# A change to a kernel

A Trainium2 kernel in raw Bass. Each change is traced through the code before it is run; then its result is given, and at the end why.

## The inputs

From the reference program:

~~~python
kernel_name = 'mk_adaln_d2_jaxref_r8_9ef1ff'
~~~

The reference program's inputs, by name, type and shape:

~~~text
L0_attn_x: float32 [2, 1024, 128]
L0_attn_Wq: float32 [128, 128]
L0_attn_bq: float32 [128]
L0_attn_Wl: float32 [128, 32]
L0_attn_bl: float32 [32]
L0_attn_Wk: float32 [32, 128]
L0_attn_bk: float32 [128]
L0_attn_Wv: float32 [32, 128]
L0_attn_bv: float32 [128]
L0_attn_Wo: float32 [128, 128]
L0_attn_bo: float32 [128]
L0_ffn_router_w: float32 [8, 128]
L0_ffn_w1_w: float32 [8, 512, 128]
L0_ffn_w1_b: float32 [8, 512]
L0_ffn_w2_w: float32 [8, 128, 512]
L0_ffn_w2_b: float32 [8, 128]
L0_ffn_wg_w: float32 [8, 512, 128]
L0_ffn_wg_b: float32 [8, 512]
L0_c: float32 [2, 128]
L0_wmod: float32 [128, 768]
L1_attn_Wq: float32 [128, 128]
L1_attn_bq: float32 [128]
L1_attn_Wk: float32 [128, 128]
L1_attn_bk: float32 [128]
L1_attn_Wv: float32 [128, 128]
L1_attn_bv: float32 [128]
L1_attn_Wo: float32 [128, 128]
L1_attn_bo: float32 [128]
L1_ffn_shared_w1: float32 [512, 128]
L1_ffn_shared_w2: float32 [128, 512]
L1_ffn_experts_w1: float32 [8, 512, 128]
L1_ffn_experts_w2: float32 [8, 128, 512]
L1_ffn_gate_w: float32 [8, 128]
L1_c: float32 [2, 128]
L1_wmod: float32 [128, 768]
~~~

## The kernel

This version passes the check below. Parts that the changes do not touch are left out, as marked.

~~~python
from contextlib import ExitStack
import numpy as np
import concourse.bass as bass
from concourse import mybir
F32 = mybir.dt.float32
BF16 = mybir.dt.bfloat16
ALU = mybir.AluOpType
ACT = mybir.ActivationFunctionType
AX = mybir.AxisListType
P = 128
B, S = 2, 1024
T = B * S
NT = T // P
BT = S // P
HEADS, DH = 16, 8
HG = 4
GB = HEADS // HG
NG = B * GB
LAT = 32
E, FF = 8, 512
FC = FF // P
HALF = 512
NH = T // HALF
PIECES = 3
KR = PIECES * PIECES * DH
KM = KR + PIECES
SCALE = float(DH) ** -0.5
EPS_LN = 1e-5
EPS_NORM = 1e-6
BIG = 1e30
C_ID, C_BLOCK, C_SEL, C_IOTA = 0, 128, 256, 384
C_END = C_IOTA + BT * E
(V_BQ0, V_BK0, V_BL0, V_BQ1, V_CT) = (0, 1, 2, 3, 4)
V_EPS = V_CT + 2 * B
V_END = V_EPS + 1
R_BV0, R_BKV1, R_BO1 = 0, 128, 384
R_END = 512
(A_WQ0, A_WL0, A_RT0, A_WQ1, A_WKV1, A_WO1, A_RT1) = (0, 128, 160, 168, 296, 552, 680)
A_END = 688
W0_W = 3 * FF + 2 * FC
W1_W = 2 * FF
def build(nc, x_in, consts_in, vecs_in, rows_in, attnw_in, lowrank_in, wo0_in, wmod_in, w2b_in, exp0_in,
          shared1_in, exp1_in, out):
    q_scr = nc.dram_tensor("q_pieces", [NG, KM, HG * S], BF16, kind="Internal").ap()
    k_scr = nc.dram_tensor("k_pieces", [NG, KM, HG * S], BF16, kind="Internal").ap()
    with ExitStack() as ctx:
        def sb(name, shape, dt=F32):
            return ctx.enter_context(nc.sbuf_tensor(name, shape, dt))
        def ps(name, shape):
            return ctx.enter_context(nc.psum_tensor(name, shape, F32))
        def sem(name):
            return ctx.enter_context(nc.semaphore(name))
        SAB = [ps("bank01", [P, 2 * HALF]), ps("bank23", [P, 2 * HALF])]
        B4, B5, B6, B7 = (ps(f"bank{i}", [P, HALF]) for i in (4, 5, 6, 7))
        consts = sb("consts", [P, C_END])
        ident = consts[:, C_ID:C_ID + P]
        block_mask = consts[:, C_BLOCK:C_BLOCK + P]
        den_sel = consts[:, C_SEL:C_SEL + P]
        iota = consts[:, C_IOTA:C_IOTA + BT * E].rearrange("p (t e) -> p t e", e=E)
        vecs = sb("vecs", [P, V_END])
        rows = sb("rows", [P, R_END])
        attnw = sb("attnw", [P, A_END])
        lowrank = sb("lowrank", [LAT, 2 * P])
        wo0 = sb("wo0", [P, GB, P])
        wo0g = sb("wo0g", [P, B, GB, P])
        wo1g = sb("wo1g", [P, B, P])
        bo1g = sb("bo1g", [P, B, P])
        wmod = sb("wmod", [P, 2, 6 * P])
        w2b = sb("w2b", [E, P])
        silu_c = sb("silu_c", [P, 2 * B])
        silu_cb = sb("silu_cb", [P, 2 * B, P])
        modc = sb("modc", [P, 2, 6, B])
        gmod = sb("gmod", [P, 2, 2, B, P])
        X = sb("X", [P, NT, P])
        hT = sb("hT", [P, T])
        XN = sb("XN", [P, BT, P])
        GT = sb("GT", [P, E + 1, NT])
        stats = sb("stats", [P, BT, 6])
        mv = sb("mv", [P, BT, 2])
        sd = sb("sd", [P, BT])
        rstd = sb("rstd", [P, BT])
        latT = sb("latT", [LAT, S])
        V_all = sb("V_all", [P, NG, BT, HG, DH])
        Vg = sb("Vg", [P, 2, BT, HG, 32])
        Kb = sb("Kb", [P, 2, HG * S], BF16)
        Qb = sb("Qb", [P, 2, HG * S], BF16)
        PV_sb = sb("PV_sb", [P, 2, HALF])
        den_r = sb("den_r", [P, HALF])
        mx = sb("mx", [P, 2, HG * BT])
        mneg = sb("mneg", [HG * BT, P])
        mres = sb("mres", [HG * BT, P])
        m3 = sb("m3", [HG * BT, 2, PIECES, P], BF16)
# ... lines 93 to 99 left out
        pieces = R1[:, 4 * S:10 * S].bitcast(BF16).rearrange("p (b n j t) -> p b n j t", b=B, n=2, j=PIECES)
        At = R1[:, 0:NG * S].rearrange("p (g t) -> p g t", g=NG)
        ZQ, TQ, QF, OT = (R1[:, i * S:(i + 1) * S] for i in range(4))
        TK = R1[:, 4 * S:5 * S].rearrange("p (i d) -> p i d", i=BT)
        KF = R1[:, 5 * S:6 * S].rearrange("p (i d) -> p i d", i=BT)
        NRM = R1[:, 6 * S:7 * S]
        KVW = 2 * P + 4
        KVt = R1[:, 7 * S:7 * S + BT * KVW].rearrange("p (i d) -> p i d", i=BT)
        KVB = R1[:, 9 * S + 512:9 * S + 512 + 2 * P]
        R2 = sb("R2", [P, 8192])
        PR = R2[:, :].rearrange("p (n h t) -> p n h t", n=4, h=HG)
        H = R2[:, 0:2 * FC * HALF].rearrange("p (n f t) -> p n f t", n=2, f=FC)
        Y = R2[:, 2 * FC * HALF:2 * FC * HALF + 2 * HALF].rearrange("p (n t) -> p n t", n=2)
        ACC = R2[:, 5120:5120 + NT * P].rearrange("p (i d) -> p i d", d=P)
        gsign = R2[:, 5120:5120 + 2 * 2 * B * P]
        zero_one = R2[:, 0:4096].bitcast(BF16).rearrange("p (n t) -> p n t", n=2)
        s_x, s_small, s_wts = sem("x_loaded"), sem("small_loaded"), sem("wts_loaded")
        s_w = [sem("expert_even_loaded"), sem("expert_odd_loaded")]
        s_wsh = sem("shared_loaded")
        s_dve, s_act, s_pool = sem("dve_chain"), sem("act_chain"), sem("pool_chain")
        s_silu, s_scb, s_modmm, s_mod = sem("silu_c_ready"), sem("silu_cb_ready"), sem("mod_products"), sem("mod_ready")
        s_var, s_sd, s_xn, s_tr, s_ht = (sem(n) for n in ("var_ready", "sd_ready", "xn_ready", "xn_turned", "ht_ready"))
        s_lat, s_latsb, s_qmm, s_kmm, s_vmm = (sem(n) for n in ("lat_mm", "lat_ready", "q_mm", "k_mm", "v_mm"))
        s_qk, s_v, s_pc = sem("qk_evacuated"), sem("v_ready"), sem("pieces_ready")
        s_zo, s_scr = sem("zero_one_ready"), sem("pieces_stored")
        s_scr2 = [sem("max_rows_even_stored"), sem("max_rows_odd_stored")]
        s_kq = [sem("kq_even_loaded"), sem("kq_odd_loaded")]
        s_mm, s_mred, s_mtr, s_mev, s_m3, s_m3c = (sem(n) for n in ("max_scores", "max_taken", "max_turned", "max_evac", "max_split", "max_split_chain"))
        s_kqm = [sem("max_kq_even_loaded"), sem("max_kq_odd_loaded")]
        s_vz, s_vg = sem("vg_padding_ready"), sem("vg_ready")
        s_st, s_ex, s_pv, s_pve, s_den, s_denr, s_at = (sem(n) for n in (
            "scores_ready", "probs_ready", "pv_done", "pv_evacuated", "den_spread", "den_recip", "attn_normed"))
        s_wog, s_wo, s_res = sem("wo_scaled"), sem("wo_done"), sem("mixture_added")
        s_lg, s_gx, s_ge, s_gate, s_gtr, s_gts, s_b2 = (sem(n) for n in (
            "logits_ready", "gate_exp_in", "gate_exp_out", "gates_ready", "gates_turned", "gates_t_ready", "bias2_ready"))
        s_acc0 = sem("acc_started")
        s_gm = [sem(f"gate_mm{i}") for i in range(2)]
        s_um = sem("up_mm")
        s_y = [sem(f"act_out{i}") for i in range(2)]
        s_h = sem("hidden_ready")
        s_o = [sem(f"down_mm{i}") for i in range(2)]
# ... lines 141 to 144 left out
        SMALL = 5
        WTS = 3
        ATT_UNITS = 2 * BT
        block = ctx.enter_context(nc.Block())
        @block.sync
        def _(sp):
            sp.dma_start(vecs[:, :], vecs_in).then_inc(s_small, 16)
            sp.dma_start(wmod[:, :, :], wmod_in).then_inc(s_small, 16)
            sp.dma_start(consts[:, :], consts_in).then_inc(s_small, 16)
            sp.dma_start(rows[:, :], rows_in).then_inc(s_small, 16)
            sp.dma_start(w2b[:, :], w2b_in).then_inc(s_small, 16)
# ... lines 156 to 163 left out
            sp.wait_ge(s_zo, 2)
            sp.dma_start(q_scr[:, KR:KM, :], zero_one[0:NG * PIECES, 0, :]).then_inc(s_scr, 16)
            sp.dma_start(k_scr[:, KR:KM, :], zero_one[0:NG * PIECES, 1, :]).then_inc(s_scr, 16)
            for b in range(B):
                for n, scr in enumerate((q_scr, k_scr)):
                    sp.wait_ge(s_pc, 2 * b + n + 1)
                    for piece in range(PIECES):
                        for rep in range(PIECES):
                            r = (rep * PIECES + piece if n == 0 else piece * PIECES + rep) * DH
                            sp.dma_start(scr[b * GB:(b + 1) * GB, r:r + DH, :].rearrange("g d (h t) -> g (d h) t", h=HG),
                                         pieces[:, b, n, piece, :]).then_inc(s_scr, 16)
            stores = 2 + B * 2 * PIECES * PIECES
            sp.wait_ge(s_scr, 16 * stores)
            for k in range(2):
                sp.dma_start(Kb[0:KR, k, :], k_scr[k, 0:KR, :]).then_inc(s_kqm[k], 16)
                sp.dma_start(Qb[0:KR, k, :], q_scr[k, 0:KR, :]).then_inc(s_kqm[k], 16)
            with sp.Fori(1, NG // 2) as i:
                for k in range(2):
                    sp.wait_ge(s_mm, (i * 2 + (k - 1)) * (HG * BT))
                    sp.dma_start(Kb[0:KR, k, :], k_scr[bass.ds(i * 2 + k, 1), 0:KR, :].rearrange("g r t -> (g r) t")).then_inc(s_kqm[k], 16)
                    sp.dma_start(Qb[0:KR, k, :], q_scr[bass.ds(i * 2 + k, 1), 0:KR, :].rearrange("g r t -> (g r) t")).then_inc(s_kqm[k], 16)
            for k in range(2):
                sp.wait_ge(s_scr2[k], 16 * (NG // 2 + 1))
            sp.wait_ge(s_mm, NG * HG * BT)
            for k in range(2):
                sp.dma_start(Kb[0:KM, k, :], k_scr[k, :, :]).then_inc(s_kq[k], 16)
                sp.dma_start(Qb[0:KM, k, :], q_scr[k, :, :]).then_inc(s_kq[k], 16)
            with sp.Fori(1, NG // 2) as i:
                for k in range(2):
                    sp.wait_ge(s_st, (i * 2 + (k - 1)) * (2 * ATT_UNITS))
                    sp.dma_start(Kb[0:KM, k, :], k_scr[bass.ds(i * 2 + k, 1), :, :].rearrange("g r t -> (g r) t")).then_inc(s_kq[k], 16)
                    sp.dma_start(Qb[0:KM, k, :], q_scr[bass.ds(i * 2 + k, 1), :, :].rearrange("g r t -> (g r) t")).then_inc(s_kq[k], 16)
            with sp.Fori(1, E // 2) as i:
                for k in range(2):
                    sp.wait_ge(s_o[0], (i * 2 + (k - 1)) * NH + 2)
                    sp.dma_start(Wb[k][:, :], exp0_in[bass.ds(i * 2 + k, 1)].rearrange("e p w -> (e p) w")).then_inc(s_w[k], 16)
            for k in range(2):
                sp.wait_ge(s_o[0], (E - 1 + k) * NH + 2)
                sp.dma_start(Wb[k][:, 0:W1_W], exp1_in[k]).then_inc(s_w[k], 16)
            with sp.Fori(1, E // 2) as i:
                for k in range(2):
                    sp.wait_ge(s_o[1], (i * 2 + k) * NH + 2)
                    sp.dma_start(Wb[k][:, 0:W1_W], exp1_in[bass.ds(i * 2 + k, 1)].rearrange("e p w -> (e p) w")).then_inc(s_w[k], 16)
            for b in range(B):
                sp.wait_ge(s_res, B + b + 1)
# ... lines 209 to 211 left out
        def _(pool):
            pool.memset(zero_one[0:NG * PIECES, 0, :], 0.0).then_inc(s_zo, 1)
            pool.memset(zero_one[0:NG * PIECES, 1, :], 1.0).then_inc(s_zo, 1)
            pool.memset(Vg[:, :, :, :, :], 0.0).then_inc(s_vz, 1)
            pool.wait_ge(s_vz, 1)
            pool.memset(Vg[:, :, :, :, DH:DH + 1], 1.0).then_inc(s_vz, 1)
            pool.wait_ge(s_vz, 2)
            pool.wait_ge(s_v, B * 2)
            pool.sem_inc(s_pv, 4)
            for k in range(2):
                pool.tensor_copy(Vg[:, k, :, :, 0:DH], V_all[:, k, :, :, :]).then_inc(s_vg, 1)
            with pool.Fori(1, NG // 2) as i:
                for k in range(2):
                    pool.wait_ge(s_pv, (i * 2 + (k - 1)) * ATT_UNITS + 4)
                    pool.tensor_copy(Vg[:, k, :, :, 0:DH],
                                     V_all[:, bass.ds(i * 2 + k, 1), :, :, :].rearrange("p g i h d -> p (g i) h d")).then_inc(s_vg, 1)
        @block.scalar
        def _(act):
            act.wait_ge(s_small, 16 * SMALL)
            act.activation(silu_c[:, :], vecs[:, V_CT:V_EPS], ACT.Silu).then_inc(s_silu, 1)
            def spread(v):
                act.wait_ge(s_var, v + 1)
                act.activation(sd[:, :], mv[:, :, 1], ACT.Sqrt, bias=vecs[:, V_EPS:V_END]).then_inc(s_sd, 1)
            for b in range(B):
                spread(b)
                for half in range(2):
                    act.wait_ge(s_lat, 2 * b + half + 1)
                    if b and not half:
                        act.wait_ge(s_vmm, 2)
                    act.activation(latT[:, half * HALF:(half + 1) * HALF], (B4, B5)[half][0:LAT, :], ACT.Identity,
                                   bias=vecs[0:LAT, V_BL0:V_BL0 + 1]).then_inc(s_latsb, 1)
            for k in range(2):
                act.sem_inc(s_scr2[k], 16)
            with act.Fori(0, NG // 2) as i:
                for k in range(2):
                    act.wait_ge(s_m3, i * 2 + k + 1)
                    act.dma_start(q_scr[bass.ds(i * 2 + k, 1), KR:KM, :].rearrange("g r (x t) -> (g x) r t", t=P),
                                  m3[:, k, :, :]).then_inc(s_scr2[k], 16)
            act.sem_inc(s_ex, 2)
            with act.Fori(0, NG // 2) as i:
                for v in range(2 * ATT_UNITS):
                    n = i * (2 * ATT_UNITS) + v
                    for pair in range(2):
                        act.wait_ge(s_st, n * 2 + (pair + 1))
                        act.wait_ge(s_pv, n + 1)
                        act.activation(PR[:, v % 4, 2 * pair:2 * pair + 2, :], SAB[pair][:, :].rearrange("p (h t) -> p h t", h=2),
                                       ACT.Exp, scale=SCALE).then_inc(s_ex, 1)
            def gate_exp(layer, b):
                j = layer * B + b
                act.wait_ge(s_gx, j + 1)
                if layer == 0:
                    act.activation(gate_w[:, 1], gate_w[:, 0], ACT.Exp).then_inc(s_ge, 1)
                else:
                    act.activation(gate_s[:, 5], gate_s[:, 4], ACT.Exp).then_inc(s_ge, 1)
            def hidden(layer, base, buf, v):
                wb = Wsh if buf == 2 else Wb[buf]
                for f in range(FC):
                    act.wait_ge(s_gm[layer], base * FC + (v * FC + f + 1))
                    if layer == 0:
                        act.wait_ge(s_h, base * FC + (v * FC + f + 1))
                        act.activation(Y[:, f % 2, :], SAB[0][:, (f % 2) * HALF:(f % 2 + 1) * HALF], ACT.Gelu,
                                       bias=wb[:, 3 * FF + f:3 * FF + f + 1]).then_inc(s_y[0], 1)
                    else:
                        if f == 0:
# ... lines 276 to 303 left out
        def _(dve):
            count = [0]
            def link(ins):
                count[0] += 1
                ins.then_inc(s_dve, 1)
                dve.wait_ge(s_dve, count[0])
            tt, ts, stt, copy = dve.tensor_tensor, dve.tensor_scalar, dve.scalar_tensor_tensor, dve.tensor_copy
            dve.wait_ge(s_silu, 1)
            copy(silu_cb[:, :, :], silu_c[:, :].unsqueeze(2).to_broadcast([P, 2 * B, P])).then_inc(s_scb, 1)
            dve.wait_ge(s_modmm, 1)
            link(copy(modc[:, :, :, :], B4[:, 0:2 * 6 * B].rearrange("p (l c b) -> p l c b", l=2, c=6)))
# ... lines 315 to 320 left out
            link(stt(out=gm, in0=gm, scalar=-1.0, in1=gm, op0=ALU.mult, op1=ALU.max))
            stt(out=gm, in0=gm, scalar=0.25, in1=gsign, op0=ALU.max, op1=ALU.mult).then_inc(s_mod, 1)
            dve.wait_ge(s_mod, 1)
            dve.wait_ge(s_wts, 16 * WTS)
            for b in range(B):
                tt(wo0g[:, b], wo0[:, :, :], gmod[:, 0, 0, b, :].unsqueeze(1).to_broadcast([P, GB, P]), ALU.mult).then_inc(s_wog, 1)
                tt(wo1g[:, b], attnw[:, A_WO1:A_WO1 + P], gmod[:, 1, 0, b, :], ALU.mult).then_inc(s_wog, 1)
                link(tt(bo1g[:, b], rows[:, R_BO1:R_BO1 + P], gmod[:, 1, 0, b, :], ALU.mult))
            def layer_norm(v):
# ... lines 330 to 352 left out
            for b in range(B):
                layer_norm(b)
                dve.wait_ge(s_qmm, b + 1)
                ts(qk32[:, b, 0, :], SAB[0][:, :], vecs[:, V_BQ0:V_BQ0 + 1], None, ALU.add).then_inc(s_qk, 1)
                dve.wait_ge(s_kmm, b + 1)
                ts(qk32[:, b, 1, :], SAB[1][:, :], vecs[:, V_BK0:V_BK0 + 1], None, ALU.add).then_inc(s_qk, 1)
                for half in range(2):
                    dve.wait_ge(s_vmm, 2 * b + half + 1)
                    for i in range(BT // 2):
                        last = tt(V_all[:, b * GB:(b + 1) * GB, half * BT // 2 + i, :, :],
                                  (B4, B5)[half][:, i * P:(i + 1) * P].rearrange("p (g h d) -> p g h d", g=GB, h=HG),
                                  rows[:, R_BV0:R_BV0 + P].rearrange("p (g h d) -> p g h d", g=GB, h=HG), ALU.add)
                    last.then_inc(s_v, 1)
                for n in range(2):
                    dve.wait_ge(s_qk, 2 * b + n + 1)
                    z = qk32[:, b, n, :]
                    link(copy(pieces[:, b, n, 0, :], z))
                    link(tt(z, z, pieces[:, b, n, 0, :], ALU.subtract))
                    link(copy(pieces[:, b, n, 1, :], z))
                    link(tt(z, z, pieces[:, b, n, 1, :], ALU.subtract))
                    copy(pieces[:, b, n, 2, :], z).then_inc(s_pc, 1)
            dve.sem_inc(s_mred, 2)
            with dve.Fori(0, NG // 2) as i:
                for k in range(2):
                    g = i * 2 + k
                    for item in range(HG * BT):
                        dve.wait_ge(s_mm, g * (HG * BT) + (item + 1))
                        dve.tensor_reduce(mx[:, k, item:item + 1], SAB[item % 2][:, :], AX.X, ALU.max).then_inc(s_mred, 1)
                    dve.wait_ge(s_mtr, g + 1)
                    ts(mneg[:, :], B4[0:HG * BT, 0:P], -1.0, None, ALU.mult).then_inc(s_m3c, 1)
                    dve.wait_ge(s_m3c, g * 5 + 1)
                    dve.wait_ge(s_scr2[k], i * 16 + 16)
                    copy(m3[:, k, 0, :], mneg[:, :]).then_inc(s_m3c, 1)
                    dve.wait_ge(s_m3c, g * 5 + 2)
                    tt(mneg[:, :], mneg[:, :], m3[:, k, 0, :], ALU.subtract).then_inc(s_m3c, 1)
                    dve.wait_ge(s_m3c, g * 5 + 3)
                    copy(m3[:, k, 1, :], mneg[:, :]).then_inc(s_m3c, 1)
                    dve.wait_ge(s_m3c, g * 5 + 4)
                    tt(mneg[:, :], mneg[:, :], m3[:, k, 1, :], ALU.subtract).then_inc(s_m3c, 1)
                    dve.wait_ge(s_m3c, g * 5 + 5)
                    copy(m3[:, k, 2, :], mneg[:, :]).then_inc(s_m3, 1)
            dve.sem_inc(s_pve, 2)
            dve.sem_inc(s_denr, 1)
            with dve.Fori(0, NG // 2) as i:
                for k in range(2):
                    g = i * 2 + k
                    for qh in range(2):
                        r = g * 2 + qh
                        dve.wait_ge(s_pv, r * BT + (BT + 4))
                        copy(PV_sb[:, qh, :], (B4, B5)[qh][:, :]).then_inc(s_pve, 1)
                        dve.wait_ge(s_den, r + 1)
                        dve.reciprocal(den_r[:, :], B6[:, :]).then_inc(s_denr, 1)
                        dve.wait_ge(s_denr, r + 2)
                        tt(At[:, bass.ds(g, 1), qh * HALF:(qh + 1) * HALF].rearrange("p g t -> p (g t)"),
                           PV_sb[:, qh, :], den_r[:, :], ALU.mult).then_inc(s_at, 1)
            def residual(j, banks, bias=None):
                b = j % B
                dve.wait_ge(s_wo, j + 1)
                for half in range(2):
                    x = X[:, b * BT + half * BT // 2:b * BT + (half + 1) * BT // 2, :]
                    last = tt(x, x, banks[half].rearrange("p (i d) -> p i d", d=P), ALU.add)
                if bias is not None:
                    link(last)
                    x = X[:, b * BT:(b + 1) * BT, :]
                    last = tt(x, x, bias.unsqueeze(1).to_broadcast([P, BT, P]), ALU.add)
                link(last)
            residual(0, (B4[:, :], B5[:, :]))
            residual(1, (SAB[1][:, 0:HALF], SAB[1][:, HALF:2 * HALF]))
            def wide(col):
                return col.unsqueeze(2).to_broadcast([P, BT, E])
            def gates(layer, b):
# ... lines 424 to 428 left out
                if layer == 0:
                    link(dve.tensor_reduce(s[0], logits, AX.X, ALU.max))
                    tt(w[0], logits, wide(s[0]), ALU.subtract).then_inc(s_gx, 1)
                    dve.wait_ge(s_ge, j + 1)
                    link(dve.tensor_reduce(s[1], w[1], AX.X, ALU.add))
# ... lines 434 to 449 left out
                if layer == 1:
                    tt(s[4], s[7], s[3], ALU.subtract).then_inc(s_gx, 1)
                    dve.wait_ge(s_ge, j + 1)
                    link(ts(s[0], s[5], 1.0, None, ALU.add))
# ... lines 454 to 458 left out
                tt(GT[:, layer:layer + E, b * BT:(b + 1) * BT].rearrange("p e t -> p t e"), w[9], w[10],
                   ALU.add).then_inc(s_gate, 1)
                dve.wait_ge(s_gate, j + 1)
            def hidden(base, buf, v):
                wb = Wb[buf]
                dve.wait_ge(s_o[0], base + (v + 1))
                for f in range(FC):
                    n = base * FC + (v * FC + f + 1)
                    dve.wait_ge(s_um, n)
                    dve.wait_ge(s_y[0], n + 2)
                    stt(out=H[:, v % 2, f, :], in0=SAB[1][:, (f % 2) * HALF:(f % 2 + 1) * HALF],
                        scalar=wb[:, 3 * FF + FC + f:3 * FF + FC + f + 1], in1=Y[:, f % 2, :],
                        op0=ALU.add, op1=ALU.mult).then_inc(s_h, 1)
            def accumulate(layer, base, e, v):
                dve.wait_ge(s_o[layer], base + (v + 3))
                n = v % NH
                for t in range(HALF // P):
                    i = n * (HALF // P) + t
                    gate = (GT[:, e, i:i + 1] if isinstance(e, int) else
                            GT[:, bass.ds(e, 1), i:i + 1].rearrange("p e t -> p (e t)"))
                    last = stt(out=ACC[:, i, :], in0=(B4, B5)[v % 2][:, t * P:(t + 1) * P],
                               scalar=gate, in1=ACC[:, i, :], op0=ALU.mult, op1=ALU.add)
                last.then_inc(s_ac[layer], 1)
            def add_mixture(layer):
                for b in range(B):
                    a, x = ACC[:, b * BT:(b + 1) * BT, :], X[:, b * BT:(b + 1) * BT, :]
                    link(tt(a, a, gmod[:, layer, 1, b, :].unsqueeze(1).to_broadcast([P, BT, P]), ALU.mult))
                    tt(x, x, a, ALU.add).then_inc(s_res, 1)
                    dve.wait_ge(s_res, layer * B + b + 1)
            for b in range(B):
                layer_norm(B + b)
            for b in range(B):
                gates(0, b)
                dve.wait_ge(s_gtr, b + 1)
                copy(gT[:, :], SAB[1][0:E, :]).then_inc(s_gts, 1)
                dve.wait_ge(s_b2, b + 1)
                for half in range(2):
# ... lines 496 to 509 left out
            for b in range(B):
# ... lines 511 to 514 left out
                link(ts(ZQ, SAB[0][:, :], vecs[:, V_BQ1:V_BQ1 + 1], None, ALU.add))
                ts(TQ, ZQ, 0.0, None, ALU.min).then_inc(s_tq, 1)
                dve.wait_ge(s_kv1, b + 1)
                for src, i0, ni in ((SAB[1], 0, 4), (B4, 4, 2), (B5, 6, 2)):
                    last = tt(KVt[:, i0:i0 + ni, 0:2 * P], src[:, :].rearrange("p (i d) -> p i d", d=2 * P),
                              rows[:, R_BKV1:R_BKV1 + 2 * P].unsqueeze(1).to_broadcast([P, ni, 2 * P]), ALU.add)
                link(last)
                ts(TK, KVt[:, :, 0:P], 0.0, None, ALU.min).then_inc(s_tq, 1)
                dve.wait_ge(s_eq, 2 * b + 1)
                stt(out=QF, in0=ZQ, scalar=0.0, in1=TQ, op0=ALU.max, op1=ALU.add).then_inc(s_qf, 1)
                dve.wait_ge(s_eq, 2 * b + 2)
                stt(out=KF, in0=KVt[:, :, 0:P], scalar=0.0, in1=TK, op0=ALU.max, op1=ALU.add).then_inc(s_kf, 1)
                dve.wait_ge(s_kvm, b + 1)
                tt(KVB[:, 0:P], B6[:, 0:P], block_mask, ALU.mult)
                ts(KVB[:, P:2 * P], block_mask, B6[:, P:P + 1], None, ALU.mult).then_inc(s_kvb, 1)
                dve.wait_ge(s_nn, b + 1)
                link(ts(NRM, SAB[1][:, :], EPS_NORM, None, ALU.max))
                link(dve.reciprocal(NRM, NRM))
                tt(OT, SAB[0][:, :], NRM, ALU.mult).then_inc(s_ot, 1)
                residual(B + b, (B4[:, :], B5[:, :]), bo1g[:, b, :])
            for b in range(B):
# ... lines 536 to 549 left out
        def _(pe):
# ... lines 551 to 553 left out
            for l in range(2):
                for c in range(6):
                    o = (l * 6 + c) * B
                    mm(B4[:, o:o + B], wmod[:, l, c * P:(c + 1) * P], silu_c[:, l * B:(l + 1) * B], start=True, stop=True)
            pe.wait_ge(s_scb, 1)
            for l in range(2):
                for kind in range(2):
                    for b in range(B):
                        o = ((l * 2 + kind) * B + b) * P
                        last = mm(SAB[0][:, o:o + P], silu_cb[:, l * B + b, :], wmod[:, l, (3 * kind + 2) * P:(3 * kind + 3) * P],
                                  start=True, stop=True)
            last.then_inc(s_modmm, 1)
            def turn(v):
                pe.wait_ge(s_xn, v + 1)
                if v:
                    pe.wait_ge(s_ht, v)
                for i in range(BT):
                    last = pe.transpose((B6, B7)[i // 4][:, (i % 4) * P:(i % 4 + 1) * P], XN[:, i, :], ident)
                last.then_inc(s_tr, 1)
                pe.wait_ge(s_ht, v + 1)
            pe.wait_ge(s_wts, 16 * WTS)
            pe.wait_ge(s_mod, 1)
            for b in range(B):
                turn(b)
                if b:
                    pe.wait_ge(s_v, 2 * b)
                for half in range(2):
                    h = hT[:, b * S + half * HALF:b * S + (half + 1) * HALF]
                    mm((B4, B5)[half][0:LAT, :], attnw[:, A_WL0:A_WL0 + LAT], h, start=True, stop=True).then_inc(s_lat, 1)
                if b:
                    pe.wait_ge(s_qk, 2 * b)
                for half in range(2):
                    h = hT[:, b * S + half * HALF:b * S + (half + 1) * HALF]
                    last = mm(SAB[0][:, half * HALF:(half + 1) * HALF], attnw[:, A_WQ0:A_WQ0 + P], h, start=True, stop=True)
                last.then_inc(s_qmm, 1)
                pe.wait_ge(s_latsb, 2 * b + 2)
                for half in range(2):
                    last = mm(SAB[1][:, half * HALF:(half + 1) * HALF], lowrank[:, 0:P],
                              latT[:, half * HALF:(half + 1) * HALF], start=True, stop=True)
                last.then_inc(s_kmm, 1)
                for half in range(2):
                    for i in range(BT // 2):
                        t = half * BT // 2 + i
                        last = mm((B4, B5)[half][:, i * P:(i + 1) * P], latT[:, t * P:(t + 1) * P], lowrank[:, P:2 * P],
                                  start=True, stop=True)
                    last.then_inc(s_vmm, 1)
            pe.wait_ge(s_qk, 2 * B)
            pe.wait_ge(s_v, 2 * B)
            with pe.Fori(0, NG // 2) as i:
                for k in range(2):
                    g = i * 2 + k
                    pe.wait_ge(s_kqm[k], i * 32 + 32)
                    for item in range(HG * BT):
                        h, qt = divmod(item, BT)
                        pe.wait_ge(s_mred, g * (HG * BT) + (item + 1))
                        for half in range(2):
                            last = mm(SAB[item % 2][:, half * HALF:(half + 1) * HALF],
                                      Qb[0:KR, k, h * S + qt * P:h * S + (qt + 1) * P],
                                      Kb[0:KR, k, h * S + half * HALF:h * S + (half + 1) * HALF], start=True, stop=True)
                        last.then_inc(s_mm, 1)
                    pe.wait_ge(s_mred, g * (HG * BT) + (HG * BT + 2))
                    pe.transpose(B4[0:HG * BT, 0:P], mx[:, k, :], ident).then_inc(s_mtr, 1)
            with pe.Fori(0, NG // 2) as i:
                def spread_den(r):
                    pe.wait_ge(s_pve, i * 4 + (r + 3))
                    pe.wait_ge(s_denr, i * 4 + (r + 1))
                    mm(B6[:, :], den_sel, PV_sb[:, r % 2, :], start=True, stop=True).then_inc(s_den, 1)
                for v in range(2 * ATT_UNITS + 1):
                    if v < 2 * ATT_UNITS:
                        k, qh, kt = v // ATT_UNITS, v // BT % 2, v % BT
                        if v % ATT_UNITS == 0:
                            pe.wait_ge(s_kq[k], i * 32 + 32)
                        for pair in range(2):
                            pe.wait_ge(s_ex, i * (4 * ATT_UNITS) + (2 * v + pair + 1))
                            for h in (2 * pair, 2 * pair + 1):
                                last = mm(SAB[pair][:, (h % 2) * HALF:(h % 2 + 1) * HALF],
                                          Kb[0:KM, k, h * S + kt * P:h * S + (kt + 1) * P],
                                          Qb[0:KM, k, h * S + qh * HALF:h * S + (qh + 1) * HALF], start=True, stop=True)
# ... lines 632 to 656 left out
            def router(layer, b):
                for t in range(BT):
                    o = b * HALF + t * E
                    c = (A_RT0, A_RT1)[layer]
                    last = mm(SAB[0][:, o:o + E], hT[:, (b * BT + t) * P:(b * BT + t + 1) * P], attnw[:, c:c + E],
                              start=True, stop=True)
                last.then_inc(s_lg, 1)
# ... lines 664 to 680 left out
            def up(layer, base, buf, v, f):
                wb = Wsh if buf == 2 else Wb[buf]
                h = hT[:, (v % NH) * HALF:(v % NH + 1) * HALF]
                n = base * FC + (v * FC + f + 1)
                pe.wait_ge(s_y[layer], n)
                mm(SAB[0][:, (f % 2) * HALF:(f % 2 + 1) * HALF], wb[:, f * P:(f + 1) * P], h,
                   start=True, stop=True).then_inc(s_gm[layer], 1)
                if layer == 0:
                    pe.wait_ge(s_h, n)
                    mm(SAB[1][:, (f % 2) * HALF:(f % 2 + 1) * HALF], wb[:, FF + f * P:FF + (f + 1) * P], h,
                       start=True, stop=True).then_inc(s_um, 1)
            def down(layer, base, buf, v, t):
                wb = Wsh if buf == 2 else Wb[buf]
                w0 = (2 * FF, FF)[layer]
                if t == 0:
                    pe.wait_ge((s_h, s_y[1])[layer], base * FC + (v * FC + FC + 2))
                    pe.wait_ge(s_ac[layer], base + (v + 1))
                for f in range(FC):
                    last = mm((B4, B5)[v % 2][:, t * P:(t + 1) * P], H[:, v % 2, f, t * P:(t + 1) * P],
                              wb[:, w0 + f * P:w0 + (f + 1) * P], start=(f == 0), stop=(f == FC - 1))
                if t == HALF // P - 1:
                    last.then_inc(s_o[layer], 1)
            def experts(layer, base, bufs, first_wait):
                n = len(bufs) * NH
                for v in range(n + 1):
                    if v < n and v % NH == 0:
                        first_wait(bufs[v // NH])
                    for j in range(FC):
                        if v < n:
                            up(layer, base, bufs[v // NH], v, j)
                        if v:
                            down(layer, base, bufs[(v - 1) // NH], v - 1, j)
# ... lines 713 to 752 left out
            experts(1, 0, (2,), lambda k: pe.wait_ge(s_wsh, 16))
            with pe.Fori(0, E // 2) as i:
                experts(1, i * (2 * NH) + NH, (0, 1), lambda k: pe.wait_ge(s_w[k], i * 16 + (E // 2 + 1) * 16))
def kernel(**inputs):
    import concourse.bacc as bacc
    from concourse.bass_utils import run_bass_kernel_spmd
    a = {k: np.asarray(v) for k, v in inputs.items()}
    f32 = np.float32
    consts = np.zeros((P, C_END), f32)
    consts[:, C_ID:C_ID + P] = np.eye(P)
    consts[:, C_BLOCK:C_BLOCK + P] = np.kron(np.eye(HEADS), np.ones((DH, DH)))
    for h in range(HG):
        consts[32 * h + DH, C_SEL + 32 * h:C_SEL + 32 * h + 32] = 1
    consts[:, C_IOTA:] = np.tile(np.arange(E), BT)
    def turned(w):
        return w.reshape(w.shape[:-1] + (GB, HG, DH)).swapaxes(-1, -2).reshape(w.shape)
    vecs = np.zeros((P, V_END), f32)
    vecs[:, V_BQ0] = turned(a["L0_attn_bq"])
    vecs[:, V_BK0] = turned(a["L0_attn_bk"])
    vecs[0:LAT, V_BL0] = a["L0_attn_bl"]
    vecs[:, V_BQ1] = a["L1_attn_bq"]
    vecs[:, V_CT:V_CT + B] = a["L0_c"].T
    vecs[:, V_CT + B:V_CT + 2 * B] = a["L1_c"].T
    vecs[:, V_EPS] = EPS_LN
    rows = np.concatenate([a["L0_attn_bv"], a["L1_attn_bk"], a["L1_attn_bv"], a["L1_attn_bo"]])
    rows = np.ascontiguousarray(np.broadcast_to(rows, (P, R_END)))
    attnw = np.concatenate([turned(a["L0_attn_Wq"]), a["L0_attn_Wl"], a["L0_ffn_router_w"].T, a["L1_attn_Wq"],
                            a["L1_attn_Wk"], a["L1_attn_Wv"], a["L1_attn_Wo"], a["L1_ffn_gate_w"].T], axis=1)
    lowrank = np.concatenate([turned(a["L0_attn_Wk"]), a["L0_attn_Wv"]], axis=1)
# ... lines 782 to 787 left out
    def up(w):
        return w.transpose(0, 2, 1)
    def down(w):
        return w.transpose(0, 2, 1).reshape(-1, FC, P, P).transpose(0, 2, 1, 3).reshape(-1, P, FF)
    def bias(w):
        return w.reshape(-1, FC, P).transpose(0, 2, 1)
    exp0 = np.concatenate([up(a["L0_ffn_wg_w"]), up(a["L0_ffn_w1_w"]), down(a["L0_ffn_w2_w"]),
# ... lines 795 to 799 left out
    for name, x in (("x", a["L0_attn_x"]), ("consts", consts), ("vecs", vecs), ("rows", rows), ("attnw", attnw),
# ... lines 801 to 803 left out
        args.append(nc.dram_tensor(name + "_dram", x.shape, mybir.dt.from_np(x.dtype), kind="ExternalInput").ap())
    out = nc.dram_tensor("out_dram", (B, S, P), F32, kind="ExternalOutput").ap()
# ... lines 806 to 809 left out
~~~

## The check

Each version is built for the chip and then run in the instruction-level simulator with its race detector on. The run must end, and the outputs must be finite and agree with the reference within bounds. A version can fail by a data race, a semaphore race, a deadlock, NaN or inf, wrong values, a read of memory that it has not written, or a refusal by the build. The simulator fills memory that was never written with NaN and refuses most reads of bytes that still belong to an earlier tile.

## Change 1, to the kernel above

~~~diff
--- before.py
+++ after.py
@@ -28,8 +28,10 @@
 EPS_LN = 1e-5
 EPS_NORM = 1e-6
 BIG = 1e30
+SAFE_SCORE = 60.0
 C_ID, C_BLOCK, C_SEL, C_IOTA = 0, 128, 256, 384
-C_END = C_IOTA + BT * E
+C_HEAD = C_IOTA + BT * E
+C_END = C_HEAD + HEADS
 (V_BQ0, V_BK0, V_BL0, V_BQ1, V_CT) = (0, 1, 2, 3, 4)
 V_EPS = V_CT + 2 * B
 V_END = V_EPS + 1
@@ -71,6 +73,10 @@
         silu_cb = sb("silu_cb", [P, 2 * B, P])
         modc = sb("modc", [P, 2, 6, B])
         gmod = sb("gmod", [P, 2, 2, B, P])
+        norms = sb("norms", [HEADS, B, 2, 2])
+        norm_s = sb("norm_s", [HEADS, 4])
+        worst = sb("worst", [1, 2])
+        need_max = sb("need_max", [1, 1], mybir.dt.int32)
         X = sb("X", [P, NT, P])
         hT = sb("hT", [P, T])
         XN = sb("XN", [P, BT, P])
@@ -112,6 +118,7 @@
         Y = R2[:, 2 * FC * HALF:2 * FC * HALF + 2 * HALF].rearrange("p (n t) -> p n t", n=2)
         ACC = R2[:, 5120:5120 + NT * P].rearrange("p (i d) -> p i d", d=P)
         gsign = R2[:, 5120:5120 + 2 * 2 * B * P]
+        SQ = R2[:, 6144:8192].rearrange("p (n t) -> p n t", n=2)
         zero_one = R2[:, 0:4096].bitcast(BF16).rearrange("p (n t) -> p n t", n=2)
         s_x, s_small, s_wts = sem("x_loaded"), sem("small_loaded"), sem("wts_loaded")
         s_w = [sem("expert_even_loaded"), sem("expert_odd_loaded")]
@@ -121,6 +128,8 @@
         s_var, s_sd, s_xn, s_tr, s_ht = (sem(n) for n in ("var_ready", "sd_ready", "xn_ready", "xn_turned", "ht_ready"))
         s_lat, s_latsb, s_qmm, s_kmm, s_vmm = (sem(n) for n in ("lat_mm", "lat_ready", "q_mm", "k_mm", "v_mm"))
         s_qk, s_v, s_pc = sem("qk_evacuated"), sem("v_ready"), sem("pieces_ready")
+        s_sq, s_nb, s_nr, s_nt, s_ntr, s_flag = (sem(n) for n in (
+            "squares_ready", "norms_summed", "norms_taken", "norm_bound", "norm_bound_turned", "need_max_ready"))
         s_zo, s_scr = sem("zero_one_ready"), sem("pieces_stored")
         s_scr2 = [sem("max_rows_even_stored"), sem("max_rows_odd_stored")]
         s_kq = [sem("kq_even_loaded"), sem("kq_odd_loaded")]
@@ -174,17 +183,20 @@
                                          pieces[:, b, n, piece, :]).then_inc(s_scr, 16)
             stores = 2 + B * 2 * PIECES * PIECES
             sp.wait_ge(s_scr, 16 * stores)
-            for k in range(2):
-                sp.dma_start(Kb[0:KR, k, :], k_scr[k, 0:KR, :]).then_inc(s_kqm[k], 16)
-                sp.dma_start(Qb[0:KR, k, :], q_scr[k, 0:KR, :]).then_inc(s_kqm[k], 16)
-            with sp.Fori(1, NG // 2) as i:
+            sp.wait_ge(s_flag, 1)
+            flag = sp.value_load(need_max[0:1, 0:1], min_val=0, max_val=1)
+            with sp.If(flag != 0):
                 for k in range(2):
-                    sp.wait_ge(s_mm, (i * 2 + (k - 1)) * (HG * BT))
-                    sp.dma_start(Kb[0:KR, k, :], k_scr[bass.ds(i * 2 + k, 1), 0:KR, :].rearrange("g r t -> (g r) t")).then_inc(s_kqm[k], 16)
-                    sp.dma_start(Qb[0:KR, k, :], q_scr[bass.ds(i * 2 + k, 1), 0:KR, :].rearrange("g r t -> (g r) t")).then_inc(s_kqm[k], 16)
-            for k in range(2):
-                sp.wait_ge(s_scr2[k], 16 * (NG // 2 + 1))
-            sp.wait_ge(s_mm, NG * HG * BT)
+                    sp.dma_start(Kb[0:KR, k, :], k_scr[k, 0:KR, :]).then_inc(s_kqm[k], 16)
+                    sp.dma_start(Qb[0:KR, k, :], q_scr[k, 0:KR, :]).then_inc(s_kqm[k], 16)
+                with sp.Fori(1, NG // 2) as i:
+                    for k in range(2):
+                        sp.wait_ge(s_mm, (i * 2 + (k - 1)) * (HG * BT))
+                        sp.dma_start(Kb[0:KR, k, :], k_scr[bass.ds(i * 2 + k, 1), 0:KR, :].rearrange("g r t -> (g r) t")).then_inc(s_kqm[k], 16)
+                        sp.dma_start(Qb[0:KR, k, :], q_scr[bass.ds(i * 2 + k, 1), 0:KR, :].rearrange("g r t -> (g r) t")).then_inc(s_kqm[k], 16)
+                for k in range(2):
+                    sp.wait_ge(s_scr2[k], 16 * (NG // 2 + 1))
+                sp.wait_ge(s_mm, NG * HG * BT)
             for k in range(2):
                 sp.dma_start(Kb[0:KM, k, :], k_scr[k, :, :]).then_inc(s_kq[k], 16)
                 sp.dma_start(Qb[0:KM, k, :], q_scr[k, :, :]).then_inc(s_kq[k], 16)
@@ -240,13 +252,22 @@
                         act.wait_ge(s_vmm, 2)
                     act.activation(latT[:, half * HALF:(half + 1) * HALF], (B4, B5)[half][0:LAT, :], ACT.Identity,
                                    bias=vecs[0:LAT, V_BL0:V_BL0 + 1]).then_inc(s_latsb, 1)
-            for k in range(2):
-                act.sem_inc(s_scr2[k], 16)
-            with act.Fori(0, NG // 2) as i:
+                for n in range(2):
+                    act.wait_ge(s_qk, 2 * b + n + 1)
+                    if b:
+                        act.wait_ge(s_nb, 2 * n + 2)
+                    act.activation(SQ[:, n, :], SAB[n][:, :], ACT.Square,
+                                   bias=vecs[:, V_BQ0 + n:V_BQ0 + n + 1]).then_inc(s_sq, 1)
+            act.wait_ge(s_flag, 1)
+            flag = act.value_load(need_max[0:1, 0:1], min_val=0, max_val=1)
+            with act.If(flag != 0):
                 for k in range(2):
-                    act.wait_ge(s_m3, i * 2 + k + 1)
-                    act.dma_start(q_scr[bass.ds(i * 2 + k, 1), KR:KM, :].rearrange("g r (x t) -> (g x) r t", t=P),
-                                  m3[:, k, :, :]).then_inc(s_scr2[k], 16)
+                    act.sem_inc(s_scr2[k], 16)
+                with act.Fori(0, NG // 2) as i:
+                    for k in range(2):
+                        act.wait_ge(s_m3, i * 2 + k + 1)
+                        act.dma_start(q_scr[bass.ds(i * 2 + k, 1), KR:KM, :].rearrange("g r (x t) -> (g x) r t", t=P),
+                                      m3[:, k, :, :]).then_inc(s_scr2[k], 16)
             act.sem_inc(s_ex, 2)
             with act.Fori(0, NG // 2) as i:
                 for v in range(2 * ATT_UNITS):
@@ -371,26 +392,44 @@
                     link(copy(pieces[:, b, n, 1, :], z))
                     link(tt(z, z, pieces[:, b, n, 1, :], ALU.subtract))
                     copy(pieces[:, b, n, 2, :], z).then_inc(s_pc, 1)
-            dve.sem_inc(s_mred, 2)
-            with dve.Fori(0, NG // 2) as i:
-                for k in range(2):
-                    g = i * 2 + k
-                    for item in range(HG * BT):
-                        dve.wait_ge(s_mm, g * (HG * BT) + (item + 1))
-                        dve.tensor_reduce(mx[:, k, item:item + 1], SAB[item % 2][:, :], AX.X, ALU.max).then_inc(s_mred, 1)
-                    dve.wait_ge(s_mtr, g + 1)
-                    ts(mneg[:, :], B4[0:HG * BT, 0:P], -1.0, None, ALU.mult).then_inc(s_m3c, 1)
-                    dve.wait_ge(s_m3c, g * 5 + 1)
-                    dve.wait_ge(s_scr2[k], i * 16 + 16)
-                    copy(m3[:, k, 0, :], mneg[:, :]).then_inc(s_m3c, 1)
-                    dve.wait_ge(s_m3c, g * 5 + 2)
-                    tt(mneg[:, :], mneg[:, :], m3[:, k, 0, :], ALU.subtract).then_inc(s_m3c, 1)
-                    dve.wait_ge(s_m3c, g * 5 + 3)
-                    copy(m3[:, k, 1, :], mneg[:, :]).then_inc(s_m3c, 1)
-                    dve.wait_ge(s_m3c, g * 5 + 4)
-                    tt(mneg[:, :], mneg[:, :], m3[:, k, 1, :], ALU.subtract).then_inc(s_m3c, 1)
-                    dve.wait_ge(s_m3c, g * 5 + 5)
-                    copy(m3[:, k, 2, :], mneg[:, :]).then_inc(s_m3, 1)
+                for n in range(2):
+                    for half in range(2):
+                        dve.wait_ge(s_nb, (2 * b + n) * 2 + half + 1)
+                        dve.tensor_reduce(norms[:, b, n, half:half + 1], (B6, B7)[half][0:HEADS, :], AX.X,
+                                          ALU.max).then_inc(s_nr, 1)
+            dve.wait_ge(s_nr, 4 * B)
+            link(dve.tensor_reduce(norm_s[:, :], norms[:, :, :, :].rearrange("p b n h -> p (b n) h"), AX.X, ALU.max))
+            for b in range(B):
+                last = tt(norms[:, b, 0, 0:1], norm_s[:, 2 * b:2 * b + 1], norm_s[:, 2 * b + 1:2 * b + 2], ALU.mult)
+            link(last)
+            tt(norm_s[:, 0:1], norms[:, 0, 0, 0:1], norms[:, 1, 0, 0:1], ALU.max).then_inc(s_nt, 1)
+            dve.wait_ge(s_ntr, 1)
+            link(dve.tensor_reduce(worst[:, 0:1], B6[0:1, 0:HEADS], AX.X, ALU.max))
+            link(ts(worst[:, 1:2], worst[:, 0:1], (SAFE_SCORE / SCALE) ** 2, None, ALU.is_le))
+            ts(need_max[:, :], worst[:, 1:2], -1.0, 1.0, ALU.mult, ALU.add).then_inc(s_flag, 1)
+            dve.wait_ge(s_flag, 1)
+            flag = dve.value_load(need_max[0:1, 0:1], min_val=0, max_val=1)
+            with dve.If(flag != 0):
+                dve.sem_inc(s_mred, 2)
+                with dve.Fori(0, NG // 2) as i:
+                    for k in range(2):
+                        g = i * 2 + k
+                        for item in range(HG * BT):
+                            dve.wait_ge(s_mm, g * (HG * BT) + (item + 1))
+                            dve.tensor_reduce(mx[:, k, item:item + 1], SAB[item % 2][:, :], AX.X, ALU.max).then_inc(s_mred, 1)
+                        dve.wait_ge(s_mtr, g + 1)
+                        ts(mneg[:, :], B4[0:HG * BT, 0:P], -1.0, None, ALU.mult).then_inc(s_m3c, 1)
+                        dve.wait_ge(s_m3c, g * 5 + 1)
+                        dve.wait_ge(s_scr2[k], i * 16 + 16)
+                        copy(m3[:, k, 0, :], mneg[:, :]).then_inc(s_m3c, 1)
+                        dve.wait_ge(s_m3c, g * 5 + 2)
+                        tt(mneg[:, :], mneg[:, :], m3[:, k, 0, :], ALU.subtract).then_inc(s_m3c, 1)
+                        dve.wait_ge(s_m3c, g * 5 + 3)
+                        copy(m3[:, k, 1, :], mneg[:, :]).then_inc(s_m3c, 1)
+                        dve.wait_ge(s_m3c, g * 5 + 4)
+                        tt(mneg[:, :], mneg[:, :], m3[:, k, 1, :], ALU.subtract).then_inc(s_m3c, 1)
+                        dve.wait_ge(s_m3c, g * 5 + 5)
+                        copy(m3[:, k, 2, :], mneg[:, :]).then_inc(s_m3, 1)
             dve.sem_inc(s_pve, 2)
             dve.sem_inc(s_denr, 1)
             with dve.Fori(0, NG // 2) as i:
@@ -565,6 +604,8 @@
             last.then_inc(s_modmm, 1)
             def turn(v):
                 pe.wait_ge(s_xn, v + 1)
+                if v == 1:
+                    pe.wait_ge(s_nr, 4)
                 if v:
                     pe.wait_ge(s_ht, v)
                 for i in range(BT):
@@ -577,11 +618,13 @@
                 turn(b)
                 if b:
                     pe.wait_ge(s_v, 2 * b)
+                    pe.wait_ge(s_nr, 4 * b)
                 for half in range(2):
                     h = hT[:, b * S + half * HALF:b * S + (half + 1) * HALF]
                     mm((B4, B5)[half][0:LAT, :], attnw[:, A_WL0:A_WL0 + LAT], h, start=True, stop=True).then_inc(s_lat, 1)
                 if b:
                     pe.wait_ge(s_qk, 2 * b)
+                    pe.wait_ge(s_sq, 2 * b)
                 for half in range(2):
                     h = hT[:, b * S + half * HALF:b * S + (half + 1) * HALF]
                     last = mm(SAB[0][:, half * HALF:(half + 1) * HALF], attnw[:, A_WQ0:A_WQ0 + P], h, start=True, stop=True)
@@ -597,22 +640,35 @@
                         last = mm((B4, B5)[half][:, i * P:(i + 1) * P], latT[:, t * P:(t + 1) * P], lowrank[:, P:2 * P],
                                   start=True, stop=True)
                     last.then_inc(s_vmm, 1)
+                for n in range(2):
+                    pe.wait_ge(s_sq, 2 * b + n + 1)
+                    for half in range(2):
+                        if n:
+                            pe.wait_ge(s_nr, 4 * b + half + 1)
+                        mm((B6, B7)[half][0:HEADS, :], consts[:, C_HEAD:C_HEAD + HEADS], SQ[:, n, half * HALF:(half + 1) * HALF],
+                           start=True, stop=True).then_inc(s_nb, 1)
+            pe.wait_ge(s_nt, 1)
+            pe.transpose(B6[0:1, 0:HEADS], norm_s[:, 0:1], ident[0:HEADS, 0:HEADS]).then_inc(s_ntr, 1)
             pe.wait_ge(s_qk, 2 * B)
+            pe.wait_ge(s_sq, 2 * B)
             pe.wait_ge(s_v, 2 * B)
-            with pe.Fori(0, NG // 2) as i:
-                for k in range(2):
-                    g = i * 2 + k
-                    pe.wait_ge(s_kqm[k], i * 32 + 32)
-                    for item in range(HG * BT):
-                        h, qt = divmod(item, BT)
-                        pe.wait_ge(s_mred, g * (HG * BT) + (item + 1))
-                        for half in range(2):
-                            last = mm(SAB[item % 2][:, half * HALF:(half + 1) * HALF],
-                                      Qb[0:KR, k, h * S + qt * P:h * S + (qt + 1) * P],
-                                      Kb[0:KR, k, h * S + half * HALF:h * S + (half + 1) * HALF], start=True, stop=True)
-                        last.then_inc(s_mm, 1)
-                    pe.wait_ge(s_mred, g * (HG * BT) + (HG * BT + 2))
-                    pe.transpose(B4[0:HG * BT, 0:P], mx[:, k, :], ident).then_inc(s_mtr, 1)
+            pe.wait_ge(s_flag, 1)
+            flag = pe.value_load(need_max[0:1, 0:1], min_val=0, max_val=1)
+            with pe.If(flag != 0):
+                with pe.Fori(0, NG // 2) as i:
+                    for k in range(2):
+                        g = i * 2 + k
+                        pe.wait_ge(s_kqm[k], i * 32 + 32)
+                        for item in range(HG * BT):
+                            h, qt = divmod(item, BT)
+                            pe.wait_ge(s_mred, g * (HG * BT) + (item + 1))
+                            for half in range(2):
+                                last = mm(SAB[item % 2][:, half * HALF:(half + 1) * HALF],
+                                          Qb[0:KR, k, h * S + qt * P:h * S + (qt + 1) * P],
+                                          Kb[0:KR, k, h * S + half * HALF:h * S + (half + 1) * HALF], start=True, stop=True)
+                            last.then_inc(s_mm, 1)
+                        pe.wait_ge(s_mred, g * (HG * BT) + (HG * BT + 2))
+                        pe.transpose(B4[0:HG * BT, 0:P], mx[:, k, :], ident).then_inc(s_mtr, 1)
             with pe.Fori(0, NG // 2) as i:
                 def spread_den(r):
                     pe.wait_ge(s_pve, i * 4 + (r + 3))
@@ -763,7 +819,8 @@
     consts[:, C_BLOCK:C_BLOCK + P] = np.kron(np.eye(HEADS), np.ones((DH, DH)))
     for h in range(HG):
         consts[32 * h + DH, C_SEL + 32 * h:C_SEL + 32 * h + 32] = 1
-    consts[:, C_IOTA:] = np.tile(np.arange(E), BT)
+    consts[:, C_IOTA:C_HEAD] = np.tile(np.arange(E), BT)
+    consts[np.arange(P), C_HEAD + np.arange(P) // (HG * DH) * HG + np.arange(P) % HG] = 1
     def turned(w):
         return w.reshape(w.shape[:-1] + (GB, HG, DH)).swapaxes(-1, -2).reshape(w.shape)
     vecs = np.zeros((P, V_END), f32)
~~~

### Trace

**Step 1. Hunks in order.**
- Constants: `SAFE_SCORE = 60.0`; `consts` gains 16 columns from `C_HEAD`.
- New SBUF tensors: `norms` [16,2,2,2], `norm_s` [16,4], `worst` [1,2], `need_max` [1,1] int32.
- `SQ` = `R2[:, 6144:8192]`, two halves of 1024 fp32.
- Semaphores `s_sq, s_nb, s_nr, s_nt, s_ntr, s_flag`.
- Sync: waits on `s_flag`, loads `flag`, and puts the max-pass loads and waits under `sp.If`.
- Scalar: squares `SAB[n]` into `SQ`; the max-row stores go under an If.
- Vector: reduces B6/B7 into `norms`, computes `need_max`; the max pass goes under an If.
- Tensor: new waits on `s_nr` and `s_sq`, norm products in B6/B7, one transpose into B6, an If round the max pass.
- Host: `iota` fill ends at `C_HEAD`; a head selector is written.

**Step 2. Host selector.** Does column p//32*4 + p%4 name the right head? `turned` reshapes columns to (GB, HG, DH) and swaps the last two, so p = g*32 + d*4 + h with HG=4, DH=8. The head is g*4 + h, which is p//32*4 + p%4. For p=37, g=1, d=1, h=1, head 5; the formula gives 4+1=5. The `iota` slice is 384:448 and `C_HEAD`=448, so `np.tile(np.arange(E), BT)` with 64 values fits. Correct.

**Step 3. Aliasing of `SQ`.** `gsign` is 5120:6144 and `zero_one` is 0:4096, so neither touches 6144:8192. `PR` slot 3 does cover 6144:8192; it is written by the exp at v=3. That exp waits on `s_st`, incremented by score matmuls which PE issues after the norm matmuls; the Trainium skill (tensor engine page) states that matmuls start and complete in program order. The exp therefore follows the last read of `SQ`. `H`, `Y` and `ACC` come later still.

**Step 4. Scalar squares against SAB.** For b=0, n=0: `act.wait_ge(s_qk, 1)`; the increment is on Vector's evacuation of `SAB[0]`, so the data exist and Vector is off those banks. n=1 waits for 2, the evacuation of `SAB[1]`. PE meanwhile writes B4/B5. For b=1, PE rewrites `SAB[0]` only after `s_qk` 2 and `s_sq` 2; `SAB[1]` follows in PE order. At b=1, the ACT waits are `s_qk` 3 and 4. Overwriting `SQ[:, 0]` requires `s_nb` ≥ 2, both halves of n=0 read; `SQ[:, 1]` requires 4. The bias column is `V_BQ0 + n`, 0 for q and 1 for k, matching Vector's adds. A Square ACTIVATE with PSUM input and fp32 SBUF output is a legal operand set.

**Step 5. B6/B7 handover.** PE's `turn(0)` ends on `pe.wait_ge(s_ht, 1)`; the evacuation body is left out (layer_norm), but that wait precedes the new products. Increments of `s_nb` for b=0: n0h0→1, n0h1→2, n1h0→3, n1h1→4. Vector waits (2b+n)*2+half+1 = 1,2,3,4, then 5..8. PE's n=1 writes wait on `s_nr` 4b+half+1: 1 for B6, 2 for B7, then 5 and 6; those are the reduces of the same banks. For b=1, n=0 writes B6 after `turn(1)`, which waited for `s_nr` 4 and then `s_ht` 2. No bank is shared between PE and Vector in any window. Shapes: K=128, M=16, N=512, one bank.

**Step 6. Circular waits in the prologue?** Vector b=0: qk evacuations, V, pieces, then `s_nb` 1..4. PE needs `s_sq` 1 and 2 for these; ACT needs `s_qk` 1 and 2, already given. ACT reaches the squares after `s_latsb` 2, which releases PE's k product. Then Vector enters `layer_norm(1)`, ACT `spread(1)`, PE `turn(1)` with `s_nr` 4 met. The b=1 round repeats with 5..8. ACT's `s_vmm` 2 wait at b=1 is met from PE's b=0 products, which precede the norm products. No cycle.

**Step 7. The bound.** After `s_nr` 8, the reduce of [16,4,2] gives `norm_s` in order q0,k0,q1,k1, linked. Products use columns 2b and 2b+1, into `norms[:, b, 0, 0:1]`; `link(last)` sits on the second product of a queue that the Trainium skill calls strict FIFO. Is the first product's completion covered? It precedes the last one on the same engine, and the one semaphore wait lies before the max, so the reader is held by a completion wait. The max overwrites `norm_s[:, 0:1]` after both readers. `s_nt` then releases `pe.transpose(B6[0:1, 0:HEADS], ...)`: in [16,1], identity [16,16], out [1,16]. B6's last reader was an earlier reduce, before `s_nt`. Vector waits `s_ntr`, reduces [1,16], compares with (60/SCALE)², and writes 1 − le as int32. By Cauchy-Schwarz |score·SCALE| ≤ 60 when the flag is 0. Every byte of `worst`, `norms` and `need_max` is written before its read.

**Step 8. Skipped arm: semaphores.** `s_mred`, `s_mm`, `s_mtr`, `s_m3`, `s_m3c`, `s_scr2`, `s_kqm` are printed only inside the four Ifs, and all four engines take the same branch from one value after `s_flag`. `need_max` is never rewritten. `act.sem_inc(s_ex, 2)`, `s_pve` 2 and `s_denr` 1 remain outside. `link` is not used inside Vector's If, so `count` agrees either way. Nothing waits for a missing increment.

**Step 9. Skipped arm: data order.** SAB: first scores wait on `s_ex` from `sem_inc`; PE earlier waited `s_qk` 4 and `s_sq` 4, so both readers are done. B4/B5: `s_v` 4. B6: `s_flag`. `Kb`/`Qb` are loaded into fresh tensors, after `s_scr` 16*stores, so DRAM rows KR:KM hold the zero and one fills. `zero_one` under `PR` is read by DMAs before that same wait, then kq load, score, exp: ordered. `At` over `pieces` is ordered through `s_scr`, `s_kq`, `s_pv`. `m3`, `mx` and `mneg` are never read.

**Step 10. Values in the skipped arm.** Rows 72..74 contribute 0·1, so probabilities are exp(score) up to e^60 ≈ 1.1e26; 1024 of them sum to about 1.2e29, within fp32, and the reciprocal is about 1e-29 or more, normal. The quotient is unchanged mathematically.

**Step 11. Taken arm and builder.** Bodies are the former ones, indented, with `s_scr2` seeds kept in the arm. Their SAB start is guarded by `s_sq` 4. Growth is about 124 bytes per partition. Whether `value_load` and `If` accept these forms on each engine the Trainium skill does not say; nothing printed contradicts it.

**Step 12. Weighing.** No fault was found. The riskiest new access is the ACT read of `SAB[n]` against PE's next-batch q product, closed by `pe.wait_ge(s_sq, 2 * b)`; next is the reuse of B6/B7, closed by the `s_nr` waits. The remaining doubt lies in the branch construct and left-out lines. The forecast is a pass.

Verdict before the run: it passes the check (chance of passing: 83 in 100).

### Result

The version passed the check.

## Why change 1 passed

A near version failed with a data race:

~~~text
PsumBankConflict: PSUM bank conflict (core 0): Activation READ(bank01) and the earlier DVE READ(bank01) both use PSUM bank 0, partitions 0-31, and nothing orders them: the earlier instruction is DVE instruction #43 and engine Activation is only synchronized with DVE instructions through #42.
[cut]
~~~

From that version to this one:

~~~diff
--- before.py
+++ after.py
@@ -254,5 +254,5 @@
                                    bias=vecs[0:LAT, V_BL0:V_BL0 + 1]).then_inc(s_latsb, 1)
                 for n in range(2):
-                    act.wait_ge((s_qmm, s_kmm)[n], b + 1)
+                    act.wait_ge(s_qk, 2 * b + n + 1)
                     if b:
                         act.wait_ge(s_nb, 2 * n + 2)
@@ -625,4 +625,5 @@
                 if b:
                     pe.wait_ge(s_qk, 2 * b)
+                    pe.wait_ge(s_sq, 2 * b)
                 for half in range(2):
                     h = hT[:, b * S + half * HALF:b * S + (half + 1) * HALF]
@@ -650,4 +651,5 @@
             pe.transpose(B6[0:1, 0:HEADS], norm_s[:, 0:1], ident[0:HEADS, 0:HEADS]).then_inc(s_ntr, 1)
             pe.wait_ge(s_qk, 2 * B)
+            pe.wait_ge(s_sq, 2 * B)
             pe.wait_ge(s_v, 2 * B)
             pe.wait_ge(s_flag, 1)
~~~

The easiest place to break was the two engines reading one score bank. Vector evacuates `SAB[0]` with `ts(qk32[:, b, 0, :], SAB[0][:, :], ...)`, and ScalarE now squares the same bank. `act.wait_ge(s_qk, 2 * b + n + 1)` keeps them apart: `s_qk` is incremented by that evacuation, so for b=0 ScalarE waits for 1 and 2, for b=1 for 3 and 4.

The near version waited on `(s_qmm, s_kmm)[n]`, which only says that the product is there. Vector and ScalarE were then both released by TensorE. The message reports exactly this: Activation READ and DVE READ of bank01, ordered only through #42 and not #43. DVE #43 is likely the evacuation of `SAB[0]`.

The deciding rule is in the message and agrees with the Trainium skill's PSUM page: two engines on one bank and quadrant collide, reads against reads included, so the near version could raise the collision error on a chip (not run).

The two added `s_sq` waits do not decide it: the norm loop's `pe.wait_ge(s_sq, 2 * b + n + 1)` has already reached 2 before the b=1 q product and 4 before the max pass.

The trace in hindsight. The forecast was right. Step 4 decided it: it reads the `s_qk` wait as proof that "Vector is off those banks".

Step 12 is false in "closed by `pe.wait_ge(s_sq, 2 * b)`": that line asks for 2, which the norm loop's wait at b=0, n=1 has already met. It also ranks the TensorE write first, while the near run failed on ScalarE against Vector.

Step 3 rests on a left-out line for the `s_st` increment, and step 5 on the left-out `s_ht` evacuation. The pass settles step 11's doubt about `value_load` and `If` for the build; it does not show which branch the test inputs took.

To carry over. When a second engine is given a read of a PSUM bank that another engine already evacuates, check that something orders the two reads, as the wait on the evacuation's semaphore does here, and that they are not merely both released by the matmul's, since two reads of one bank also collide.
